# A change to a kernel

A Trainium2 kernel in Tile for eight cores. Each change is traced through the code before it is run; then its result is given, and at the end why.

## The inputs

From the reference program:

~~~python
kernel_name = 'mk_prb_d2_jaxref_r8_1374e3'
~~~

The reference program's inputs, by name, type and shape, before any split over the cores:

~~~text
L0_attn_x: bfloat16 [32, 256, 128]
L0_attn_W_qkv: bfloat16 [128, 384]
L0_attn_W_out: bfloat16 [128, 128]
L0_ffn_router_w: bfloat16 [64, 128]
L0_ffn_e_bias: bfloat16 [64]
L0_ffn_Wg: bfloat16 [64, 128, 64]
L0_ffn_Wu: bfloat16 [64, 128, 64]
L0_ffn_Wd: bfloat16 [64, 64, 128]
L0_ffn_SWg: bfloat16 [128, 128]
L0_ffn_SWu: bfloat16 [128, 128]
L0_ffn_SWd: bfloat16 [128, 128]
L1_attn_Wq: bfloat16 [128, 128]
L1_attn_bq: bfloat16 [128]
L1_attn_Wk: bfloat16 [128, 128]
L1_attn_bk: bfloat16 [128]
L1_attn_Wv: bfloat16 [128, 128]
L1_attn_bv: bfloat16 [128]
L1_attn_Wm1: bfloat16 [256, 128]
L1_attn_bm1: bfloat16 [128]
L1_attn_Wm2: bfloat16 [128, 128]
L1_attn_bm2: bfloat16 [128]
L1_attn_Wo: bfloat16 [256, 128]
L1_attn_bo: bfloat16 [128]
L1_ffn_gate_w: bfloat16 [8, 128]
L1_ffn_w1: bfloat16 [8, 256, 128]
L1_ffn_w2: bfloat16 [8, 128, 256]
L1_ffn_w3: bfloat16 [8, 256, 128]
~~~

## The kernel

This version passes the check below.

~~~python
import contextlib
import numpy as np
import ml_dtypes
import concourse.bass as bass
import concourse.tile as tile
from concourse import mybir
BF = mybir.dt.bfloat16
HF = mybir.dt.float16
I32 = mybir.dt.int32
U16 = mybir.dt.uint16
F32 = mybir.dt.float32
ACT = mybir.ActivationFunctionType
ALU = mybir.AluOpType
AX = mybir.AxisListType
def input_shard_spec():
    eight = (("core_a", "core_b", "hbm"), None, None)
    return {"L0_attn_x": eight, "L0_ffn_Wg": eight, "L0_ffn_Wu": eight, "L0_ffn_Wd": eight,
            "L1_ffn_w1": eight, "L1_ffn_w2": eight, "L1_ffn_w3": eight}
def _constants():
    P = np.arange(128)
    ident = np.eye(128, dtype=np.float32)
    blk = (P[:, None] // 8 == P[None, :] // 8).astype(np.float32)
    M2 = np.arange(256)
    caus = np.concatenate([np.where(M2[None, :] > 2 * P[:, None] + a, -1e30, 0.0) for a in range(2)], 1).astype(np.float32)
    inv = (1.0 / 500000.0 ** (np.arange(0, 8, 2, dtype=np.float32) / 8)).astype(np.float32)
    t = np.arange(256, dtype=np.float32)
    fr = t[:, None] * inv[None, :]
    emb = np.concatenate([fr, fr], -1)
    cos, sin = np.cos(emb), np.sin(emb)
    sc = 8.0 ** -0.5
    order = np.concatenate([2 * P, 2 * P + 1])
    cosq = np.tile(cos[order].T, (16, 1)) * sc
    sinq = np.tile(sin[order].T, (16, 1)) * sc
    ctk = cos.reshape(128, 16)
    stk = sin.reshape(128, 16)
    blkc = (P[:, None] // 8 == np.arange(16)[None, :]).astype(np.float32)
    cat = np.concatenate([ident, blk, blkc, cosq, sinq, ctk, stk], 1).astype(np.float16)
    E = np.arange(64)
    same = (E[:, None] % 2 == E[None, :] % 2).astype(np.float32)
    lower = same * (E[None, :] < E[:, None])
    rows = E[None, :].repeat(64, 0)
    cols = np.stack([32.0 * E, 64.0 * (E // 2), E % 2], 1)
    sort = np.concatenate([same, lower, cols, rows], 1).astype(np.float16)
    return np.concatenate([ident, caus], 1).astype(ml_dtypes.bfloat16), cat, sort
def kernel(tc, ins, outs):
    nc = tc.nc
    V, S, G, T, SY = nc.vector, nc.scalar, nc.gpsimd, nc.tensor, nc.sync
    out = outs[0]
    cb_np, ch_np, cs_np = _constants()
    constb = nc.inline_tensor(cb_np, name="kconstb")
    consth = nc.inline_tensor(ch_np, name="kconsth")
    consts_ = nc.inline_tensor(cs_np, name="kconsts")
    NCONST = ch_np.shape[1]
    coef_dr = nc.dram_tensor("coef_dr", [2, 64, 512], HF)
    gate_dr = nc.dram_tensor("gate_dr", [8, 1024], HF)
    ET = mybir.EngineType
    MAIN = 20
    CH = 4
    NQ = 6
    with (
        tc.tile_pool(name="w", bufs=1) as wp,
        tc.tile_pool(name="a", bufs=1) as ap_,
        tc.tile_pool(name="r", bufs=2) as rp,
        tc.tile_pool(name="r4", bufs=7) as r4,
        tc.tile_pool(name="cbp", bufs=7) as cbp,
        tc.tile_pool(name="sgp", bufs=4) as sgp,
        tc.tile_pool(name="bp", bufs=3) as bp,
        tc.tile_pool(name="ps", bufs=6, space=bass.MemoryType.PSUM) as pp,
        tc.tile_pool(name="pa", bufs=1, space=bass.MemoryType.PSUM) as pa,
    ):
        cnt = [0]
        def ps(shape=(128, 512), dt=F32):
            cnt[0] += 1
            return pp.tile(list(shape), dt, tag="ps", name=f"ps{cnt[0]}")
        def st(pool, shape, dt=HF, name=None, tag=None):
            cnt[0] += 1
            kw = {"tag": tag} if tag else {}
            return pool.tile(list(shape), dt, name=name or f"t{cnt[0]}", **kw)
        S.preload_act_table_set("natural_log_exp_and_others")
        x_sb = st(wp, [128, 8, 128], BF, name="x_sb")
        xr = ins["L0_attn_x"][:, :, :].rearrange("b (p h) d -> p b (h d)", p=128)
        cbf = st(wp, [128, 640], BF, name="cbf")
        rw_sb = st(wp, [64, 128], BF, name="rw_sb")
        eb_sb = st(wp, [128, 64], BF, name="eb_sb")
        ebc = st(wp, [64, 1], BF, name="ebc")
        csr = st(wp, [64, cs_np.shape[1]], name="csr")
        wqkv = st(wp, [128, 384], BF, name="wqkv")
        cst = st(wp, [128, NCONST], name="cst")
        SY.dma_start(out=x_sb[:, 0:4, :].rearrange("p (b h) d -> p b (h d)", b=2), in_=xr[:, 0:2, :])
        S.dma_start(out=ebc[:], in_=ins["L0_ffn_e_bias"][:].unsqueeze(1))
        SY.dma_start(out=rw_sb[:], in_=ins["L0_ffn_router_w"][:, :])
        S.dma_start(out=cbf[:, 0:128], in_=constb[:, 0:128])
        SY.dma_start(out=eb_sb[:], in_=ins["L0_ffn_e_bias"][:].unsqueeze(0).to_broadcast([128, 64]))
        S.dma_start(out=csr[:], in_=consts_[:, :])
        SY.dma_start(out=x_sb[:, 4:8, :].rearrange("p (b h) d -> p b (h d)", b=2), in_=xr[:, 2:4, :])
        swg, swu, swd = (st(wp, [128, 128], BF, name=n) for n in ("swg", "swu", "swd"))
        wout = st(wp, [128, 128], BF, name="wout")
        wg, wu = (st(bp, [128, 64, 64], BF, tag="big", name=n) for n in ("wg", "wu"))
        wd = st(bp, [128, 32, 128], BF, tag="big", name="wd")
        wsh = [st(wp, [128, 512], BF, name=f"wsh{k}", tag=f"wsh{k}") for k in range(3)]
        bcol = st(wp, [128, 4], BF, name="bcol")
        bo_sb = st(wp, [1, 128], BF, name="bo_sb")
        gw_sb = st(wp, [8, 128], BF, name="gw_sb")
        sq = {}
        for n in ("Wq", "Wk", "Wv", "Wm2"):
            sq[n] = st(wp, [128, 128], BF, name=n)
        for n in ("Wm1", "Wo"):
            sq[n] = st(wp, [128, 2, 128], BF, name=n)
        def mid_loads():
            SY.dma_start(out=swg[:], in_=ins["L0_ffn_SWg"][:, :])
            SY.dma_start(out=swu[:], in_=ins["L0_ffn_SWu"][:, :])
            SY.dma_start(out=swd[:], in_=ins["L0_ffn_SWd"][:, :])
            SY.dma_start(out=wout[:], in_=ins["L0_attn_W_out"][:, :])
        def late_loads():
            SY.dma_start(out=cbf[:, 128:640], in_=constb[:, 128:640])
            SY.dma_start(out=gw_sb[:], in_=ins["L1_ffn_gate_w"][:, :])
            for n in ("Wq", "Wk", "Wv", "Wm2"):
                SY.dma_start(out=sq[n][:], in_=ins["L1_attn_" + n][:, :])
            for n in ("Wm1", "Wo"):
                SY.dma_start(out=sq[n][:], in_=ins["L1_attn_" + n][:, :].rearrange("(a p) d -> p a d", p=128))
            for j, n in enumerate(("bq", "bv", "bm1", "bm2")):
                SY.dma_start(out=bcol[:, j:j + 1], in_=ins["L1_attn_" + n][:].unsqueeze(1))
            SY.dma_start(out=bo_sb[:], in_=ins["L1_attn_bo"][:].unsqueeze(0))
        l1rs = st(wp, [128, 1536], BF, name="l1rs", tag="l1rs")
        l1raw = l1rs[:, 0:768].rearrange("p (k f) -> p k f", k=3)
        l1sh = l1rs[:, 768:1536]
        l1w = st(wp, [128, 8, 768], BF, name="l1w")
        def l1_loads():
            for k, n in enumerate(("w1", "w3")):
                SY.dma_start(out=l1raw[:, k, :], in_=ins["L1_ffn_" + n][0, :, :].rearrange("(p a) d -> p (a d)", a=2))
            SY.dma_start(out=l1raw[:, 2, :], in_=ins["L1_ffn_w2"][0, :, :])
        def l1_transpose():
            p = ps((128, 6, 128), BF)
            for q in range(6):
                k, aa = q // 2, q % 2
                T.transpose(p[:, q, :], l1raw[:, k, 128 * aa:128 * aa + 128] if k < 2 else l1raw[:, 2, aa::2], ident)
            S.copy(l1sh, p[:].rearrange("p q f -> p (q f)"))
        def l1_gather():
            with tc.collective(replica_groups=[list(range(8))], shared_outs=[l1w[:]], sems=1) as cc:
                (recv,) = cc.sems
                cc.remote_dma_broadcast_einops(l1w[:], l1sh, remote_sem=recv, repeat="R p f -> S p R f")
                cc.wait_inc(recv, 16, acquire=[l1w[:]])
        def l1_w(e, k, aa):
            return l1w[:, e, 256 * k + 128 * aa:256 * k + 128 * aa + 128]
        ident = cbf[:, 0:128]
        caus = cbf[:, 128:640]
        idh = cst[:, 0:128]
        blkc = cst[:, 128:272]
        cosq = cst[:, 272:528]
        sinq = cst[:, 528:784]
        ctk = cst[:, 784:800].rearrange("p (a j) -> p a j", a=2)
        stk = cst[:, 800:816].rearrange("p (a j) -> p a j", a=2)
        same, lower = csr[:, 0:64], csr[:, 64:128]
        ecol, dcol, parc = csr[:, 128:129], csr[:, 129:130], csr[:, 130:131]
        iota64 = csr[:, 131:195]
        def load_shards():
            for k, n in enumerate(("Wg", "Wu")):
                SY.dma_start(out=wsh[k][:].rearrange("p (e i) -> p e i", e=8), in_=ins["L0_ffn_" + n][:, :, :].rearrange("e h i -> h e i"))
            SY.dma_start(out=wsh[2][:].rearrange("p (s h) -> p s h", s=4), in_=ins["L0_ffn_Wd"][:, :, :].rearrange("(s b) i h -> (b i) s h", b=2))
            SY.dma_start(out=cst[:], in_=consth[:, :])
            SY.dma_start(out=wqkv[:], in_=ins["L0_attn_W_qkv"][:, :])
        def gather_weights(k):
            full = (wg, wu, wd)[k][:].rearrange("p a b -> p (a b)").rearrange("p (r f) -> p r f", r=8)
            with tc.collective(replica_groups=[list(range(8))], shared_outs=[full], sems=1) as cc:
                (recv,) = cc.sems
                cc.remote_dma_broadcast_einops(full, wsh[k][:], remote_sem=recv, repeat="R p f -> S p R f")
                cc.wait_inc(recv, 16, acquire=[full])
        load_shards()
        for k in range(3):
            gather_weights(k)
        accs = [pa.tile([128, 4, 128], F32, name=f"acc{z}") for z in range(2)]
        zrow = st(wp, [1, 640], BF, name="zrow")
        G.memset(zrow[:], 0.0)
        ones1 = st(wp, [1, 128], name="ones1")
        G.memset(ones1[:], 1.0)
        onec = st(wp, [128, 1], name="onec")
        G.memset(onec[:], 1.0)
        epsc = st(wp, [128, 4], F32, name="epsc")
        G.memset(epsc[:, 2:3], -1e-6)
        G.memset(epsc[:, 3:4], 1e-6)
        G.memset(epsc[:, 0:1], 1e-5)
        G.memset(epsc[:, 1:2], -1.0)
        def accmm(i, lhsT, rhs):
            return T.matmul(accs[i // 4][:, i % 4, :], lhsT, rhs, start=False, stop=True, skip_group_check=True)
        for hb in range(2):
            T.matmul(accs[hb][:], zrow[:, 512:640], zrow[:, 0:512], start=True, stop=True, skip_group_check=True)
        rst = st(ap_, [64, 6], F32, name="rst")
        rmv = st(ap_, [64, 2], F32, name="rmv")
        V.bn_stats(rst[:], rw_sb[:])
        V.bn_aggr(rmv[:], rst[:])
        rwh, rwl = st(ap_, [64, 128], BF, name="rwh"), st(ap_, [64, 128], BF, name="rwl")
        V.tensor_scalar(rwh[:], rw_sb[:], rmv[:, 0:1], None, ALU.subtract)
        V.scalar_tensor_tensor(rwl[:], rw_sb[:], rmv[:, 0:1], rwh[:], ALU.subtract, ALU.subtract)
        p = ps((128, 2, 64), BF)
        T.transpose(p[:, 0, :], rwh[:], ident[0:64, 0:64])
        T.transpose(p[:, 1, :], rwl[:], ident[0:64, 0:64])
        rwT = st(ap_, [128, 2, 64], BF, name="rwT")
        S.copy(rwT[:], p[:])
        stt = st(ap_, [128, 8, 6], F32, name="bst")
        mv = st(ap_, [128, 8, 2], F32, name="mv")
        rstd = st(ap_, [128, 8], F32, name="rstd")
        lnv = st(ap_, [128, 8], F32, name="lnv")
        nmr = st(ap_, [128, 8], F32, name="nmr")
        nrs = st(ap_, [128, 8], F32, name="nrs")
        xn = st(ap_, [128, 8, 128], name="xn")
        xT = st(ap_, [128, 8, 128], BF, name="xT")
        xnT = st(ap_, [128, 1024], name="xnT")
        for hb in range(2):
            i4 = slice(4 * hb, 4 * hb + 4)
            p = ps((128, 4, 128), BF)
            for i in range(4 * hb, 4 * hb + 4):
                T.transpose(p[:, i - 4 * hb, :], x_sb[:, i, :], ident)
            S.copy(xT[:, i4, :], p[:])
        plog = ps((128, 8, 64))
        def ln0a(hb):
            i4 = slice(4 * hb, 4 * hb + 4)
            R4 = range(4 * hb, 4 * hb + 4)
            for i in R4:
                V.bn_stats(stt[:, i, :], x_sb[:, i, :])
            for i in R4:
                V.bn_aggr(mv[:, i, :], stt[:, i:i + 1, :])
            S.activation(lnv[:, i4], mv[:, i4, 1], ACT.Ln, bias=epsc[:, 0:1])
            S.activation(rstd[:, i4], lnv[:, i4], ACT.Exp, scale=-0.5)
            V.tensor_scalar(nrs[:, i4], rstd[:, i4], -1.0, None, ALU.mult)
            for i in R4:
                for j in range(2):
                    T.matmul(plog[:, i, :], xT[:, i, :], rwT[:, j, :], start=(j == 0), stop=(j == 1))
        def ln0b(hb, act):
            i4 = slice(4 * hb, 4 * hb + 4)
            R4 = range(4 * hb, 4 * hb + 4)
            V.tensor_tensor(nmr[:, i4], nrs[:, i4], mv[:, i4, 0], ALU.mult)
            for i in R4:
                if i % 4 < act:
                    S.activation(xn[:, i, :], x_sb[:, i, :], ACT.Identity, bias=nmr[:, i:i + 1], scale=rstd[:, i:i + 1])
                else:
                    V.tensor_scalar(xn[:, i, :], x_sb[:, i, :], mv[:, i, 0:1], rstd[:, i:i + 1], ALU.subtract, ALU.mult)
            p = ps((128, 4, 128), HF)
            for i in R4:
                T.transpose(p[:, i - 4 * hb, :], xn[:, i, :], idh)
            S.copy(xnT[:, 512 * hb:512 * hb + 512], p[:].rearrange("p a b -> p (a b)"))
        perm = idx = rrow = None
        def rank_experts():
            nonlocal perm, idx, rrow
            ebf = st(wp, [64, 1], F32, name="ebf")
            V.tensor_copy(ebf[:], ebc[:])
            parf = st(wp, [64, 1], F32, name="parf")
            V.tensor_copy(parf[:], parc)
            rk = st(wp, [64, 2], F32, name="rk")
            tmpr = st(wp, [64, 2, 64], name="tmpr")
            V.scalar_tensor_tensor(tmpr[:, 0, :], eb_sb[0:64, :], ebf[:], same, ALU.is_gt, ALU.mult, accum_out=rk[:, 0:1])
            V.scalar_tensor_tensor(tmpr[:, 1, :], eb_sb[0:64, :], ebf[:], lower, ALU.is_equal, ALU.mult, accum_out=rk[:, 1:2])
            rank = st(wp, [64, 1], F32, name="rank")
            V.tensor_tensor(rank[:], rk[:, 0:1], rk[:, 1:2], ALU.add)
            slotv = st(wp, [64, 1], F32, name="slotv")
            V.scalar_tensor_tensor(slotv[:], rank[:], 2.0, parf[:], ALU.mult, ALU.add)
            rank1 = st(wp, [64, 1], name="rank1")
            V.tensor_scalar(rank1[:], rank[:], 1.0, None, ALU.add)
            perm = st(wp, [64, 64], name="perm")
            V.tensor_scalar(perm[:], iota64, slotv[:], None, ALU.is_equal)
            yield
            pg_ = st(wp, [64, 4, 8, 16], name="pg_")
            V.tensor_copy(pg_[:], perm[:].rearrange("p (c j) -> p c j", c=4).unsqueeze(2).to_broadcast([64, 4, 8, 16]))
            pd_ = st(wp, [64, 2, 2, 4, 16], name="pd_")
            for b in range(2):
                V.tensor_copy(pd_[:, :, b, :, :], perm[:].rearrange("p (k s b) -> p k s b", k=2, b=2)[:, :, :, b].unsqueeze(2).to_broadcast([64, 2, 4, 16]))
            pidx = ps((128, 6))
            for c in range(4):
                T.matmul(pidx[:, c:c + 1], pg_[:, c, :, :].rearrange("p g j -> p (g j)"), ecol, start=True, stop=True)
            for c in range(2):
                T.matmul(pidx[:, 4 + c:5 + c], pd_[:, c, :, :, :].rearrange("p b g j -> p (b g j)"), dcol, start=True, stop=True)
            prow = ps((1, 64))
            T.matmul(prow[:], rank1[:], idh[0:64, 0:64], start=True, stop=True)
            yield
            idx = st(wp, [128, 4, 2], U16, name="idx")
            V.tensor_copy(idx[:, 0:2, :].rearrange("p a b -> p (a b)"), pidx[:, 0:4])
            V.tensor_copy(idx[:, 2:4, 0], pidx[:, 4:6])
            V.tensor_scalar(idx[:, 2:4, 1], pidx[:, 4:6], 32.0, None, ALU.add)
            rrow = st(wp, [1, 64], F32, name="rrow")
            V.tensor_copy(rrow[:], prow[:])
            yield
        ws = [[None] * 2 for _ in range(3)]
        def sort_weights(k, q):
            raw = (wg, wu, wd)[k]
            t = st(wp, [128, 32, 64], BF, name=f"ws{k}{q}")
            ws[k][q] = t
            r_ = raw[:].bitcast(F32)
            if k == 2:
                r_ = r_.rearrange("p s (q d) -> p (s q) d", q=2)
            G.indirect_copy(t[:].bitcast(F32), r_, idx[:, (2 if k == 2 else 0) + q, :], True)
        def pair_w(s):
            q, j = s // 16, s % 16
            return (ws[0][q][:, 2 * j:2 * j + 2, :].rearrange("p a b -> p (a b)"),
                    ws[1][q][:, 2 * j:2 * j + 2, :].rearrange("p a b -> p (a b)"),
                    ws[2][q][:].rearrange("p (q s) d -> p s q d", q=2)[:, j, :, :])
        coefs, coefTs, kreg = [], [None, None], [None, None]
        def router(hb):
            i4 = slice(4 * hb, 4 * hb + 4)
            sc = st(rp, [128, 4, 64], F32, tag="sc")
            for j in range(4):
                S.activation(sc[:, j, :], plog[:, 4 * hb + j, :], ACT.Exp, scale=nrs[:, 4 * hb + j:4 * hb + j + 1])
            S.activation(sc[:], sc[:], ACT.Ln, bias=1.0)
            S.activation(sc[:], sc[:], ACT.Exp, scale=-1.0)
            yield
            sfc = st(rp, [128, 4, 64], F32, tag="sfc")
            V.tensor_tensor(sfc[:], sc[:], eb_sb[:].unsqueeze(1).to_broadcast([128, 4, 64]), ALU.add)
            yield
            sv = sfc[:].rearrange("p t (g k) -> p (t g) k", k=8)
            h4, l4 = st(rp, [128, 32, 4], F32, tag="h4"), st(rp, [128, 32, 4], F32, tag="l4")
            V.tensor_tensor(h4[:], sv[:, :, 0:4], sv[:, :, 4:8], ALU.max)
            yield
            V.tensor_tensor(l4[:], sv[:, :, 0:4], sv[:, :, 4:8], ALU.min)
            yield
            h2, l2 = st(rp, [128, 32, 2], F32, tag="rh2"), st(rp, [128, 32, 2], F32, tag="rl2")
            V.tensor_tensor(h2[:], h4[:, :, 0:2], h4[:, :, 2:4], ALU.min)
            yield
            V.tensor_tensor(l2[:], l4[:, :, 0:2], l4[:, :, 2:4], ALU.max)
            yield
            V.tensor_tensor(l2[:], l2[:], h2[:], ALU.max)
            yield
            V.tensor_tensor(h2[:], h4[:, :, 0:2], h4[:, :, 2:4], ALU.max)
            yield
            g1, g2 = st(rp, [128, 32], F32, tag="g1"), st(rp, [128, 32], F32, tag="g2")
            V.tensor_tensor(g1[:], h2[:, :, 0], h2[:, :, 1], ALU.min)
            yield
            V.tensor_tensor(g2[:], l2[:, :, 0], l2[:, :, 1], ALU.max)
            yield
            V.tensor_tensor(g2[:], g2[:], g1[:], ALU.max)
            yield
            V.tensor_tensor(g1[:], h2[:, :, 0], h2[:, :, 1], ALU.max)
            yield
            gs = st(rp, [128, 4, 8], F32, tag="gs")
            V.tensor_tensor(gs[:].rearrange("p t g -> p (t g)"), g1[:], g2[:], ALU.add)
            yield
            gm8 = st(rp, [128, 4, 8], F32, tag="gm8")
            for j in range(4):
                V.max(gm8[:, j, :], gs[:, j, :])
            yield
            gmask = st(rp, [128, 32], F32, tag="gmask")
            V.tensor_tensor(gmask[:].rearrange("p (t g) -> p t g", g=8), gs[:], gm8[:, :, 3:4].to_broadcast([128, 4, 8]), ALU.is_ge)
            yield
            V.tensor_tensor(sv, sv, gmask[:].unsqueeze(2).to_broadcast([128, 32, 8]), ALU.mult)
            yield
            em8 = st(rp, [128, 4, 8], F32, tag="em8")
            rep = st(rp, [128, 4, 64], F32, tag="rep")
            ssum = st(rp, [128, 4], F32, tag="ssum")
            for j in range(4):
                V.max(em8[:, j, :], sfc[:, j, :])
            yield
            for j in range(4):
                V.match_replace(rep[:, j, :], em8[:, j, :], sfc[:, j, :], -1e30)
            yield
            for j in range(4):
                V.scalar_tensor_tensor(sc[:, j, :], rep[:, j, :], -1e29, sc[:, j, :], ALU.is_le, ALU.mult, accum_out=ssum[:, j:j + 1])
            yield
            V.tensor_scalar(ssum[:], ssum[:], 1e-20, 0.4, ALU.add, ALU.mult)
            yield
            V.reciprocal(ssum[:], ssum[:])
            yield
            coef = st(rp, [128, 4, 64], tag="coef")
            V.tensor_tensor(coef[:], sc[:], ssum[:].unsqueeze(2).to_broadcast([128, 4, 64]), ALU.mult)
            yield
            p = ps((64, 4, 128), HF)
            for j in range(4):
                T.transpose(p[:, j, :], coef[:, j, :], idh)
            pk = ps((1, 64))
            for j in range(4):
                T.matmul(pk[:], onec[:], coef[:, j, :], start=(j == 0), stop=(j == 3))
            ct = st(ap_, [64, 512], name=f"coefT{hb}")
            S.copy(ct[:], p[:].rearrange("p a b -> p (a b)"))
            coefTs[hb] = ct
            kv_ = st(rp, [1, 64], F32, tag="kv_")
            V.scalar_tensor_tensor(kv_[:], pk[:], 0.0, rrow[:], ALU.is_gt, ALU.mult)
            km = st(rp, [1, 1], F32, tag="km")
            V.tensor_reduce(km[:], kv_[:], AX.X, ALU.max)
            ki = st(ap_, [1, 1], I32, name=f"ki{hb}")
            V.tensor_copy(ki[:], km[:])
            kreg[hb] = ki
            yield
        cbt = {}
        def cb_view(hb, s):
            return cbt[(hb, s // CH)][:, s % CH, :]
        def cb_load(eng, hb, c0, n, dst):
            for b in range(2):
                src = coef_dr[hb, :, :].rearrange("(s b) t -> b s t", b=2)[b, c0:c0 + n, :].unsqueeze(0).to_broadcast([64, n, 512])
                eng.dma_start(out=dst[64 * b:64 * b + 64, 0:n, :], in_=src)
        def coef_dma(hb):
            p = ps((64, 512))
            T.matmul(p[:], perm[:], coefTs[hb][:], start=True, stop=True)
            cs_ = st(ap_, [64, 512], name=f"coefS{hb}")
            S.copy(cs_[:], p[:])
            SY.dma_start(out=coef_dr[hb, :, :], in_=cs_[:])
        def cb_main(hb, lo, hi):
            for c in range(lo, hi):
                t = cbt[(hb, c)] = st(cbp, [128, CH, 512], tag="cb", name=f"cb{hb}{c}")
                cb_load(SY, hb, CH * c, CH, t)
        wrot = st(ap_, [128, 256], BF, name="wrot")
        a = wrot[:].rearrange("p (h j) -> p h j", j=8)
        bsrc = wqkv[:, 0:256].rearrange("p (h j) -> p h j", j=8)
        G.tensor_scalar(a[:, :, 0:4], bsrc[:, :, 4:8], -1.0, None, ALU.mult)
        G.tensor_copy(a[:, :, 4:8], bsrc[:, :, 0:4])
        kf = st(ap_, [128, 2, 8, 128], name="kf")
        vo = st(ap_, [128, 8, 144], name="vo")
        G.memset(vo[:, :, 128:144], 1.0)
        qf = st(ap_, [128, 2, 1024], name="qf")
        lastexp = [None]
        def feat(fe, fr, u1, u2, tags):
            x0 = st(rp, [128, 512], tag=tags[0])
            V.tensor_tensor(x0[:], u1[:], u2[:], ALU.add)
            xm = st(rp, [128, 512], tag=tags[1])
            V.tensor_scalar(xm[:], x0[:], 0.0, None, ALU.min)
            lastexp[0] = S.activation(fe, xm[:], ACT.Exp)
            S.activation(fr, x0[:], ACT.Relu)
        def attn0(hb):
            i4 = slice(4 * hb, 4 * hb + 4)
            pk, pkr, pv = ps((128, 4, 128)), ps((128, 4, 128)), ps((128, 4, 128))
            for j in range(4):
                i = 4 * hb + j
                lt = xnT[:, 128 * i:128 * i + 128]
                T.matmul(pk[:, j, :], lt, wqkv[:, 128:256], start=True, stop=True)
                T.matmul(pkr[:, j, :], lt, wrot[:, 128:256], start=True, stop=True)
                T.matmul(pv[:, j, :], lt, wqkv[:, 256:384], start=True, stop=True)
            S.copy(vo[:, i4, 0:128], pv[:])
            pq, pqr = ps(), ps()
            T.matmul(pq[:], wqkv[:, 0:128], xnT[:, 512 * hb:512 * hb + 512], start=True, stop=True)
            T.matmul(pqr[:], wrot[:, 0:128], xnT[:, 512 * hb:512 * hb + 512], start=True, stop=True)
            q16 = [st(r4, [128, 512], tag="h") for _ in range(2)]
            S.copy(q16[0][:], pq[:])
            S.copy(q16[1][:], pqr[:])
            yield
            t1, t2 = st(rp, [128, 512], tag="rt1"), st(rp, [128, 512], tag="rt2")
            for tt, pz, tb in ((t1, pk, ctk), (t2, pkr, stk)):
                for b2 in range(2):
                    V.tensor_tensor(
                        tt[:, 256 * b2:256 * b2 + 256].rearrange("p (a h j) -> p a h j", a=2, j=8),
                        pz[:, 2 * b2:2 * b2 + 2, :].rearrange("p a (h j) -> p a h j", j=8),
                        tb.unsqueeze(2).to_broadcast([128, 2, 16, 8]), ALU.mult)
            yield
            feat(*(kf[:, z, i4, :].rearrange("p a b -> p (a b)") for z in range(2)), t1, t2, ("rx0", "rex"))
            t1, t2 = st(rp, [128, 512], tag="rt1"), st(rp, [128, 512], tag="rt2")
            for tt, pz, tb in ((t1, q16[0][:], cosq), (t2, q16[1][:], sinq)):
                V.tensor_tensor(tt[:].rearrange("p (b t) -> p b t", b=2), pz.rearrange("p (b t) -> p b t", b=2),
                                tb.unsqueeze(1).to_broadcast([128, 2, 256]), ALU.mult)
            yield
            feat(*(qf[:, z, 512 * hb:512 * hb + 512] for z in range(2)), t1, t2, ("u16", "onT"))
            yield
        def attn0_tail(hb):
            pkv = ps((128, 2, 144))
            for b2 in range(2):
                for j in range(4):
                    i = 4 * hb + 2 * b2 + j // 2
                    T.matmul(pkv[:, b2, :], kf[:, j % 2, i, :], vo[:, i, :], start=(j == 0), stop=(j == 3))
            kvm = st(rp, [128, 2, 144], tag="kvm")
            V.tensor_tensor(kvm[:], pkv[:], blkc.unsqueeze(1).to_broadcast([128, 2, 144]), ALU.mult)
            yield
            yield
            pn, pd = ps((128, 4, 128)), ps((128, 4, 16))
            for dst, cols in ((pd, slice(128, 144)), (pn, slice(0, 128))):
                for j in range(4):
                    for z in range(2):
                        qs = qf[:, z, 512 * hb + 128 * j:512 * hb + 128 * j + 128]
                        T.matmul(dst[:, j, :], qs, kvm[:, j // 2, cols], start=(z == 0), stop=(z == 1))
            dm = st(rp, [128, 4, 16], F32, tag="dm")
            V.tensor_scalar(dm[:], pd[:], 1e-6, None, ALU.max)
            V.reciprocal(dm[:], dm[:])
            yield
            on = st(rp, [128, 4, 128], tag="on")
            V.tensor_tensor(on[:].rearrange("p a (h j) -> p a h j", j=8), pn[:].rearrange("p a (h j) -> p a h j", j=8),
                            dm[:].unsqueeze(3).to_broadcast([128, 4, 16, 8]), ALU.mult)
            yield
            yield
            p = ps((128, 4, 128), HF)
            for j in range(4):
                T.transpose(p[:, j, :], on[:, j, :], idh)
            onT = st(rp, [128, 4, 128], tag="onT")
            S.copy(onT[:], p[:])
            yield
            yield
            for j in range(4):
                accmm(4 * hb + j, onT[:, j, :], wout[:])
            yield
        mulc = [0]
        lastmm, lastb, lastcm, lastsilu = [None], [None], [None], [None]
        def behind(last, f):
            if last[0] is None:
                f()
            else:
                with tc.issue_after(last[0]):
                    f()
        def mul_eng(frac):
            mulc[0] += frac
            if mulc[0] >= 1:
                mulc[0] -= 1
                return G
            return V
        class Unit:
            def __init__(self, w, rhs, base, cbv=None, frac=0.0, nat=False, pre=None, ev=False):
                self.w, self.rhs, self.base, self.cbv, self.frac, self.nat, self.pre, self.ev = w, rhs, base, cbv, frac, nat, pre, ev
            def a1(self):
                if self.pre:
                    self.pre()
                lg, lu, self.wd = self.w()
                rg, ru = self.rhs()
                pg, pu = ps(), ps()
                T.matmul(pg[:], lg, rg, start=True, stop=True)
                lastmm[0] = T.matmul(pu[:], lu, ru, start=True, stop=True).ins
                sg = st(sgp, [128, 512], tag="sg")
                lastsilu[0] = S.activation(sg[:], pg[:], ACT.Silu).ins
                if self.ev:
                    u16 = st(rp, [128, 512], tag="u16")
                    S.copy(u16[:], pu[:])
                    pu = u16
                self.pu, self.sg = pu, sg
            def a2(self):
                self.h = st(r4, [128, 512], tag="h")
                V.tensor_tensor(self.h[:], self.pu[:], self.sg[:], ALU.mult)
            def a3(self):
                if self.cbv is not None:
                    h2_ = st(r4, [128, 512], tag="h2")
                    eng = mul_eng(self.frac)
                    m = eng.tensor_tensor(h2_[:], self.h[:], self.cbv(), ALU.mult)
                    if eng is V:
                        lastcm[0] = m.ins
                    self.h = h2_
            def b(self):
                lastb[0] = unit_b(self.h, self.wd, self.base, self.nat)
        def unit_b(h, wdn, base, nat=False):
            for j in range(4):
                c0 = 256 * (j // 2) + j % 2
                m = accmm(base + j, h[:, c0:256 * (j // 2) + 256:2] if nat else h[:, 128 * j:128 * j + 128], wdn)
            return m.ins
        def xh(hb):
            return xnT[:, 512 * hb:512 * hb + 512]
        def shared0(hb):
            return Unit(lambda: (swg[:], swu[:], swd[:]), lambda: (xh(hb), xh(hb)), 4 * hb)
        def routed0(hb, s, cbv, frac, ev=False):
            return Unit(lambda: pair_w(s), lambda: (xh(hb), xh(hb)), 4 * hb, cbv, frac, ev=ev)
        def step(fillers):
            while fillers:
                try:
                    hp = fillers[0].__name__ in ("ln1", "gate")
                    with tc.high_priority() if hp else contextlib.nullcontext():
                        with contextlib.ExitStack() as order:
                            for last in (lastmm, lastsilu):
                                if last[0] is not None:
                                    order.enter_context(tc.issue_after(last[0]))
                            next(fillers[0])
                    return
                except StopIteration:
                    fillers.pop(0)
        def drain(fillers):
            while fillers:
                step(fillers)
        carry, npipe = [], [0]
        def pipe(unit, pend, lag=5):
            pend.append(unit)
            if pend[-1]:
                behind(lastb, pend[-1].a1)
            if len(pend) > 1 and pend[-2]:
                behind(lastcm, pend[-2].a2)
            if len(pend) > 2 and pend[-3]:
                pend[-3].a3()
            while len(pend) > lag:
                u = pend.pop(0)
                if u:
                    u.b()
        def run_units(units, fillers=(), rest=True, flush=True, pend=None, first=False):
            pend = carry if pend is None else pend
            lists = [f if isinstance(f, list) else [f] for f in fillers]
            lastmm[0] = lastb[0] = lastcm[0] = lastsilu[0] = None
            for u in units:
                if first:
                    for f in lists:
                        step(f)
                npipe[0] += first
                pipe(u, pend, 4 if npipe[0] > 20 else 5)
                if not first:
                    for f in lists:
                        step(f)
            if flush:
                while any(pend):
                    pipe(None, pend)
                    for f in lists:
                        step(f)
                pend.clear()
            if rest:
                for f in lists:
                    drain(f)
        cxx = st(wp, [128, CH, 512], name="cxx")
        sgx, hx = (st(wp, [128, 512], name=n, tag=t) for n, t in (("sgx", "wsh0"), ("hx", "wsh1")))
        def chunks(hb):
            n = kreg[hb]
            K = nc.values_load(n[0:1, 0:1], min_val=0, max_val=32, engines=[ET.PE, ET.Activation, ET.DVE, ET.Pool])
            pgx, pux = ps(), ps()
            def extra(c0):
                if c0 >= 32:
                    return
                with tc.If(K > c0):
                    cb_load(G, hb, c0, CH, cxx)
                    for s in range(c0, c0 + CH):
                        lg, lu, ld = pair_w(s)
                        T.matmul(pgx[:], lg, xh(hb), start=True, stop=True)
                        T.matmul(pux[:], lu, xh(hb), start=True, stop=True)
                        S.activation(sgx[:], pgx[:], ACT.Silu)
                        V.tensor_tensor(hx[:], pux[:], sgx[:], ALU.mult)
                        V.tensor_tensor(hx[:], hx[:], cxx[:, s - c0, :], ALU.mult)
                        unit_b(hx, ld, 4 * hb)
                    extra(c0 + CH)
            extra(MAIN)
        sqT = fold = bqk = bm1f = bh = bl = gwT = None
        def prep_small():
            nonlocal sqT, fold, bqk, bm1f, bh, bl, gwT
            p = ps((128, 4, 128), BF)
            for j, n in enumerate(("Wq", "Wk", "Wv", "Wm2")):
                T.transpose(p[:, j, :], sq[n][:], ident)
            yield
            sqT = st(wp, [128, 4, 128], BF, name="sqT")
            S.copy(sqT[:], p[:])
            p = ps((128, 4, 128))
            T.matmul(p[:, 0, :], sqT[:, 0, :], sqT[:, 1, :], start=True, stop=True)
            T.matmul(p[:, 1, :], sqT[:, 2, :], sq["Wo"][:, 1, :], start=True, stop=True)
            T.matmul(p[:, 2, :], sqT[:, 3, :], sq["Wo"][:, 0, :], start=True, stop=True)
            T.matmul(p[:, 3, 0:1], sqT[:, 1, :], bcol[:, 0:1], start=True, stop=True)
            yield
            fold = st(wp, [128, 3, 128], name="fold")
            S.copy(fold[:, 0:2, :], p[:, 0:2, :])
            S.mul(fold[:, 2, :], p[:, 2, :], 0.25)
            bqk = st(wp, [128, 1], F32, name="bqk")
            V.tensor_copy(bqk[:], p[:, 3, 0:1])
            bm1f = st(wp, [128, 1], F32, name="bm1f")
            V.tensor_copy(bm1f[:], bcol[:, 2:3])
            p = ps((1, 128))
            T.matmul(p[:], bcol[:, 3:4], sq["Wo"][:, 0, :], start=True, stop=False)
            T.matmul(p[:], bcol[:, 1:2], sq["Wo"][:, 1, :], start=False, stop=False)
            T.matmul(p[:], ones1[:, 0:1], bo_sb[:], start=False, stop=True)
            bh, bl = st(wp, [1, 128], name="bh"), st(wp, [1, 128], name="bl")
            V.tensor_copy(bh[:], p[:])
            V.tensor_tensor(bl[:], p[:], bh[:], ALU.subtract)
            p = ps((128, 8), BF)
            T.transpose(p[:], gw_sb[:], ident[0:8, 0:8])
            gwT = st(wp, [128, 8], BF, name="gwT")
            V.tensor_copy(gwT[:], p[:])
            yield
        x1T = st(ap_, [128, 4, 260], name="x1T")
        G.memset(x1T[:, :, 0:4], 0.0)
        xn1 = st(ap_, [128, 8, 128], name="xn1")
        mhalf = st(wp, [128, 4], F32, name="mhalf")
        G.memset(mhalf[:], -0.5)
        def x1tile(i):
            return x1T[:, i // 2, 4 + i % 2:260:2]
        def x1half(hb, w=0):
            return x1T[:, 2 * hb:2 * hb + 2, 4 - w:260 - w]
        def ln1(hb):
            acc = accs[hb]
            st1 = st(rp, [128, 4, 6], F32, tag="st1")
            mv1 = st(rp, [128, 4, 2], F32, tag="mv1")
            for i in range(4):
                V.bn_stats(st1[:, i, :], acc[:, i, :])
            for i in range(4):
                V.bn_aggr(mv1[:, i, :], st1[:, i:i + 1, :])
            ve = st(rp, [128, 4], F32, tag="ve")
            V.tensor_scalar(ve[:], mv1[:, :, 1], 1e-5, None, ALU.add)
            ngm = st(rp, [128, 4], F32, tag="ngm")
            V.tensor_scalar(ngm[:], mv1[:, :, 0], -1.0, None, ALU.mult)
            rs1 = st(rp, [128, 4], F32, tag="rs1")
            G.tensor_tensor(rs1[:], ve[:], mhalf[:], ALU.pow)
            nb1 = st(rp, [128, 4], F32, tag="nb1")
            G.tensor_tensor(nb1[:], ngm[:], rs1[:], ALU.mult)
            yield
            yield
            yield
            for i in range(4):
                o = xn1[:, 4 * hb + i, :]
                if i < 2:
                    S.activation(o, acc[:, i, :], ACT.Identity, bias=nb1[:, i:i + 1], scale=rs1[:, i:i + 1])
                else:
                    V.tensor_scalar(o, acc[:, i, :], mv1[:, i, 0:1], rs1[:, i:i + 1], ALU.subtract, ALU.mult)
            yield
            yield
            p = ps((128, 4, 128), HF)
            for j in range(4):
                T.transpose(p[:, j, :], xn1[:, 4 * hb + j, :], idh)
            S.copy(x1T[:, 2 * hb:2 * hb + 2, 4:260].rearrange("p b (c t) -> p b t c", t=2), p[:].rearrange("p (b t) c -> p b t c", b=2))
            yield
        gbs, gTs = [None, None], [None, None]
        def gate(hb):
            pgt = ps((128, 4, 8))
            for i in range(4):
                T.matmul(pgt[:, i, :], x1tile(4 * hb + i), gwT[:], start=True, stop=True)
            yield
            lg = st(rp, [128, 4, 8], F32, tag="lg")
            V.tensor_copy(lg[:], pgt[:])
            gm = st(rp, [128, 4, 8], F32, tag="gm")
            for i in range(4):
                V.max(gm[:, i, :], lg[:, i, :])
            th = st(rp, [128, 4], F32, tag="th")
            V.tensor_tensor(th[:], gm[:, :, 1], gm[:, :, 0], ALU.subtract)
            yield
            S.activation(th[:], th[:], ACT.Tanh, scale=0.5)
            yield
            w2_ = st(rp, [128, 4], F32, tag="w2_")
            V.tensor_scalar(w2_[:], th[:], 0.5, 0.5, ALU.mult, ALU.add)
            c1 = st(rp, [128, 4, 8], F32, tag="c1")
            c2 = st(rp, [128, 4, 8], F32, tag="c2")
            V.tensor_tensor(c1[:], lg[:], gm[:, :, 0:1].to_broadcast([128, 4, 8]), ALU.is_ge)
            V.tensor_tensor(c1[:], c1[:], th[:].unsqueeze(2).to_broadcast([128, 4, 8]), ALU.mult)
            V.tensor_tensor(c2[:], lg[:], gm[:, :, 1:2].to_broadcast([128, 4, 8]), ALU.is_ge)
            V.tensor_tensor(c2[:], c2[:], w2_[:].unsqueeze(2).to_broadcast([128, 4, 8]), ALU.mult)
            gwt = st(rp, [128, 4, 8], tag="gwt")
            V.tensor_tensor(gwt[:], c2[:], c1[:], ALU.subtract)
            yield
            if hb == 0:
                yield
            p = ps((8, 4, 128), HF)
            for i in range(4):
                T.transpose(p[:, i, :], gwt[:, i, :], idh)
            gT = st(rp, [8, 512], tag="gT")
            S.copy(gT[:].rearrange("p (b c t) -> p b t c", b=2, t=2), p[:].rearrange("p (b t) c -> p b t c", b=2))
            gTs[hb] = gT
            if hb == 0:
                yield
            gbs[hb] = st(bp, [128, 8, 512], tag="big", name=f"gb{hb}")
            SY.dma_start(out=gate_dr[:, 512 * hb:512 * hb + 512], in_=gT[:])
            for c in range(2):
                SY.dma_start(out=gbs[hb][:, 4 * c:4 * c + 4, :],
                             in_=gate_dr[4 * c:4 * c + 4, 512 * hb:512 * hb + 512].unsqueeze(0).to_broadcast([128, 4, 512]))
            yield
        isd = float(1.0 / np.sqrt(128.0))
        qp = st(ap_, [128, 1024], name="qp")
        vp = st(ap_, [128, 8, 128], name="vp")
        def attn1(hb):
            p = ps()
            T.matmul(p[:], fold[:, 0, :], x1half(hb), start=True, stop=True)
            S.activation(qp[:, 512 * hb:512 * hb + 512], p[:], ACT.Identity, bias=bqk[:])
            p = ps((128, 4, 128))
            for j in range(4):
                b, c = 2 * hb + j // 2, j % 2
                T.matmul(p[:, j, :], x1T[:, b, 4 + 128 * c:132 + 128 * c], fold[:, 1, :], start=True, stop=True)
            S.copy(vp[:, 4 * hb:4 * hb + 4, :], p[:])
            yield
            yield
            m8 = st(rp, [128, 4, 8], F32, tag="m8")
            regs = []
            for b in (2 * hb, 2 * hb + 1):
                if not regs:
                    scs = st(cbp, [128, 4, 256], F32, tag="cb", name=f"scs{hb}")
                psc = ps((128, 2, 256))
                for a in range(2):
                    rg = psc[:, a, :]
                    T.matmul(rg, qp[:, 256 * b + a:256 * b + 256:2], x1T[:, b, 4:260], start=True, stop=False, skip_group_check=True)
                    T.matmul(rg, ident, caus[:, 256 * a:256 * a + 256], start=False, stop=True, skip_group_check=True)
                    regs.append(scs[:, len(regs), :])
                S.copy(scs[:, len(regs) - 2:len(regs), :], psc[:])
            for k_, rg in enumerate(regs):
                V.max(m8[:, k_, :], rg)
            yield
            nm = st(rp, [128, 4], F32, tag="nm")
            V.tensor_scalar(nm[:], m8[:, :, 0], -isd, None, ALU.mult)
            yield
            exs, rsum = [], st(rp, [128, 4], F32, tag="rsum")
            for k_, rg in enumerate(regs):
                ex = st(rp, [128, 256], F32, tag=("rt1", "rt2", "rx0", "rx1")[k_])
                S.activation(ex[:], rg, ACT.Exp, bias=nm[:, k_:k_ + 1], scale=isd)
                exs.append(ex)
            pbs = []
            yield
            for k_, rg in enumerate(regs):
                V.scalar_tensor_tensor(exs[k_][:], rg, m8[:, k_, 7:8], exs[k_][:], ALU.is_ge, ALU.mult, accum_out=rsum[:, k_:k_ + 1])
            V.reciprocal(rsum[:], rsum[:])
            yield
            for bb in range(2):
                pb = st(rp, [128, 2, 256], tag="rex")
                for a in range(2):
                    k_ = 2 * bb + a
                    V.tensor_scalar(pb[:, a, :], exs[k_][:], rsum[:, k_:k_ + 1], None, ALU.mult)
                pbs.append(pb)
            yield
            yield
            for bb in range(2):
                b = 2 * hb + bb
                p = ps((128, 2, 2, 128), HF)
                for a in range(2):
                    for c in range(2):
                        T.transpose(p[:, a, c, :], pbs[bb][:, a, 128 * c:128 * c + 128], idh)
                pT = st(rp, [128, 2, 2, 128], tag="kvm")
                S.copy(pT[:], p[:])
                pbs[bb] = pT
            yield
            yield
            for bb in range(2):
                b = 2 * hb + bb
                for a in range(2):
                    for c in range(2):
                        accmm(2 * b + a, pbs[bb][:, a, c, :], vp[:, 2 * b + c, :])
            yield
            for z in (bh, bl):
                T.matmul(accs[hb][:], ones1[:], z[:].unsqueeze(1).to_broadcast([1, 4, 128]), start=False, stop=True, skip_group_check=True)
            yield
        lBs = []
        def local1(hb):
            if not lBs:
                lBs.append(st(wp, [128, 4, 260], name="lB", tag="l1rs"))
                G.memset(lBs[0][:, :, 0:4], 0.0)
            lB = lBs[0]
            pA, pB = ps(), ps()
            T.matmul(pA[:], sq["Wm1"][:, 0, :], x1half(hb), start=True, stop=True)
            T.matmul(pB[:], sq["Wm1"][:, 1, :], x1half(hb), start=True, stop=True)
            lA = st(rp, [128, 2, 256], tag="u16")
            S.activation(lA[:], pA[:].rearrange("p (b t) -> p b t", b=2), ACT.Identity, bias=bm1f[:])
            S.copy(lB[:, 2 * hb:2 * hb + 2, 4:260], pB[:].rearrange("p (b t) -> p b t", b=2))
            yield
            yield
            zs, sws = {}, {}
            for n in range(1, 12):
                if n <= 4:
                    zs[n] = st(r4, [128, 2, 256], tag="h2")
                    G.tensor_tensor(zs[n][:], lA[:], lB[:, 2 * hb:2 * hb + 2, 4 - n:260 - n], ALU.add)
                if n - 4 in zs:
                    sws[n - 4] = st(r4, [128, 512], tag="h2")
                    S.activation(sws[n - 4][:], zs[n - 4][:].rearrange("p b t -> p (b t)"), ACT.Silu)
                if n - 7 in sws:
                    unit_b(sws[n - 7], fold[:, 2, :], 4 * hb, True)
                yield
        def gather(hb):
            y = st(ap_, [128, 4, 128], BF, name=f"y{hb}")
            V.tensor_copy(y[:], accs[hb][:])
            every = st(bp, [128, 8, 512], BF, tag="big", name=f"every{hb}")
            with tc.collective(replica_groups=[list(range(8))], shared_outs=[every[:]], sems=1) as cc:
                (recv,) = cc.sems
                cc.remote_dma_broadcast_einops(every[:], y[:].rearrange("p a b -> p (a b)"), remote_sem=recv, repeat="R p f -> S p R f")
                cc.wait_inc(recv, 16, acquire=[every[:]])
            ov = out[:, :, :].rearrange("(r z b) (p h) d -> z p r b (h d)", z=2, b=2, p=128)
            for r in range(8):
                SY.dma_start(out=ov[hb][:, r, :, :], in_=every[:, r, :].rearrange("p (b d) -> p b d", b=2))
        def gather_quarter(b):
            y = st(ap_, [128, 2, 128], BF, name=f"y{b}")
            V.tensor_copy(y[:], accs[b // 2][:, 2 * (b % 2):2 * (b % 2) + 2, :])
            every = st(bp, [128, 8, 256], BF, tag="big", name=f"every{b}")
            with tc.collective(replica_groups=[list(range(8))], shared_outs=[every[:]], sems=1) as cc:
                (recv,) = cc.sems
                cc.remote_dma_broadcast_einops(every[:], y[:].rearrange("p a b -> p (a b)"), remote_sem=recv, repeat="R p f -> S p R f")
                cc.wait_inc(recv, 16, acquire=[every[:]])
            ov = out[:, :, :].rearrange("(r q) (p h) d -> q p r (h d)", q=4, p=128)
            for c in range(2):
                (S if c == 1 and b == 3 else SY).dma_start(out=ov[b][:, 4 * c:4 * c + 4, :], in_=every[:, 4 * c:4 * c + 4, :])
        class Half(Unit):
            def __init__(self, e, aa, b):
                self.e, self.aa, self.bt = e, aa, b
            def a1(self):
                e, aa, b = self.e, self.aa, self.bt
                if aa == 0:
                    for z in range(3):
                        mkxc(b // 2, e + z, V)
                p = ps((128, 2, 256))
                T.matmul(p[:, 0, :], l1_w(e, 0, aa), x1T[:, b, 4:260], start=True, stop=True)
                lastmm[0] = T.matmul(p[:, 1, :], l1_w(e, 1, aa), allxc[b // 2][e][:, b % 2, :], start=True, stop=True).ins
                sg = st(sgp, [128, 256], tag="sg")
                lastsilu[0] = S.activation(sg[:], p[:, 0, :], ACT.Silu).ins
                self.p, self.sg = p, sg
            def a2(self):
                self.h = st(r4, [128, 256], tag="h")
                V.tensor_tensor(self.h[:], self.p[:, 1, :], self.sg[:], ALU.mult)
            def a3(self):
                pass
            def b(self):
                for a in range(2):
                    m = accmm(2 * self.bt + a, self.h[:, a::2], l1_w(self.e, 2, self.aa))
                lastb[0] = m.ins
        def alternate(*gs):
            gs = list(gs)
            while gs:
                for g in list(gs):
                    try:
                        next(g)
                    except StopIteration:
                        gs.remove(g)
        PAD = {ET.Pool}
        ALLM = {ET.Pool, ET.PE, ET.Activation, ET.DVE}
        W = (5, 13, 33, 24, 36, 41)
        def wait(n):
            for _ in range(n):
                yield
        allxc = [{}, {}]
        def mkxc(hb, e, eng):
                xcs = allxc[hb]
                if e < 8 and e not in xcs:
                    xc = st(r4, [128, 2, 256], tag="xc")
                    eng.tensor_tensor(xc[:], x1half(hb), gbs[hb][:, e, :].rearrange("p (b t) -> p b t", b=2), ALU.mult)
                    xcs[e] = xc
        def moe1(hb, pool_from):
            xcs = allxc[hb]
            def mk(e, aa):
                def pre():
                    if hb == 1:
                        mkxc(hb, e + aa, V)
                    elif aa == 0:
                        for z in range(3):
                            mkxc(hb, e + z, V if (e + z) % 2 == pool_from else G)
                return Unit(lambda: (l1_w(e, 0, aa), l1_w(e, 1, aa), l1_w(e, 2, aa)), lambda: (x1half(hb), xcs[e][:]),
                            4 * hb, nat=True, pre=pre)
            return [mk(e, aa) for e in range(8) for aa in range(2)]
        with tc.manual_schedule(engines=PAD):
            ln0a(0)
            rk_ = rank_experts()
            next(rk_)
            r0, r1 = router(0), router(1)
            next(r0)
            ln0a(1)
            next(rk_)
            next(r1)
            ln0b(0, 1)
            next(rk_)
            a0, a1 = attn0(0), attn0(1)
            l1_loads()
            for _ in range(6):
                next(r0)
            ln0b(1, 1)
            next(a0)
            for q in range(2):
                for k in range(3):
                    sort_weights(k, q)
            l1_transpose()
            l1_gather()
            alternate(r0, a0, a1)
            coef_dma(0)
            mid_loads()
            cb_main(0, 0, 5)
            for i in range(8):
                accmm(i, xT[:, i, :], ident)
            late_loads()
            def route1():
                yield from r1
                coef_dma(1)
                cb_main(1, 0, 2)
                yield
            rt = [route1()]
            with tc.issue_after(lastexp[0].ins):
                run_units([shared0(0), shared0(1)] + [routed0(0, s, (lambda s=s: cb_view(0, s)), 0.6 if s > 4 else 0.0, s % 3 == 0) for s in range(MAIN)],
                          [[attn0_tail(0), attn0_tail(1), prep_small()], rt, rt], flush=False)
        cb_main(1, 2, 5)
        chunks(0)
        chunks(1)
        def pre_xc(hb, n):
            prev = None
            for e in range(n + 1):
                if prev is not None:
                    xc = allxc[hb][e - 1] = st(r4, [128, 2, 256], tag="xc")
                    V.tensor_tensor(xc[:], x1half(hb), prev[:], ALU.mult)
                if e < n:
                    prev = ps((128, 2, 256))
                    T.matmul(prev[:], idh[0:8, e:e + 1].to_broadcast([8, 128]), gTs[hb][:], start=True, stop=True)
                yield
        f0 = [wait(W[0]), ln1(0), gate(0)]
        g0 = [wait(W[1]), attn1(0)]
        h0 = [wait(W[2]), local1(0)]
        f1 = [wait(W[3]), ln1(1), gate(1), pre_xc(1, 3)]
        g1 = [wait(W[4]), attn1(1)]
        h1 = [wait(W[5]), local1(1)]
        m0, m1 = moe1(0, 1), moe1(1, 1)
        ha, hc = ([Half(n // 2, n % 2, b) for n in range(16 - NQ, 16)] for b in (2, 3))
        with tc.manual_schedule(engines=ALLM):
            run_units([routed0(1, s, (lambda s=s: cb_view(1, s)), (0.4 if s < 8 else 0.6) if s < 16 else 0.0) for s in range(MAIN)] + m0 + m1[:10],
                      [f0, g0, h0, f1, g1, h1], rest=False, first=True, flush=False)
            drain(f0)
            drain(g0)
            drain(h0)
        gather(0)
        with tc.manual_schedule(engines=ALLM):
            run_units(m1[10:16 - NQ] + ha + hc[:5], [f1, g1, h1], flush=False, first=True)
        gather_quarter(2)
        with tc.manual_schedule(engines=ALLM):
            run_units(hc[5:])
        gather_quarter(3)
~~~

## The check

Each version is built for the chip and then run in the instruction-level simulator with its race detector on. The run must end, and the outputs must be finite and agree with the reference within bounds. A version can fail by a data race, a semaphore race, a deadlock, NaN or inf, wrong values, a read of memory that it has not written, or a refusal by the build. The simulator fills memory that was never written with NaN and refuses most reads of bytes that still belong to an earlier tile. Tile gives a tile its slot at its first write; tiles of one tag take their slots in the order in which the code first writes them, while other ready work may be reordered; a deadlock over slots is found when the kernel is built.

## Change 1, to the kernel above

~~~diff
--- before.py
+++ after.py
@@ -875,7 +875,7 @@
                         gs.remove(g)
         PAD = {ET.Pool}
         ALLM = {ET.Pool, ET.PE, ET.Activation, ET.DVE}
-        W = (5, 13, 33, 24, 36, 41)
+        W = (5, 13, 20, 24, 38, 31)
         def wait(n):
             for _ in range(n):
                 yield
~~~

### Trace

1. One hunk: `W = (5, 13, 33, 24, 36, 41)` becomes `(5, 13, 20, 24, 38, 31)`. Three delays move: W[2] for `local1(0)` (33 to 20), W[4] for `attn1(1)` (36 to 38), W[5] for `local1(1)` (41 to 31). Touched by the moved code: `x1T`, `accs`, `lB` (tag `l1rs`), tags `u16`, `h2`, `ps`, `cb`, `rt1`..`rex`, `kvm`. No shape or semaphore is edited.

2. Clock. With `first=True`, each unit first steps the lists f0, g0, h0, f1, g1, h1, then pipes. `wait(n)` uses steps 1..n, and step n+1 pops it and runs the next generator's first segment in the same step. Phase one has 20+16+10 = 46 units.

3. Is `x1T` written before the earlier `local1` reads it? `ln1` writes it in its 6th segment. For half 0, W[0]=5, so segments run at steps 6..11 and `x1T` is written at 11; `local1(0)` starts at 21. For half 1, W[3]=24, so segments run at 25..30 and the write is at 30; `local1(1)` starts at 32. Two steps of margin in traced order, so a tracked read-after-write dependency exists in both cases. `attn1(1)` starts at 39.

4. Does an early addition corrupt what `ln1` reads from `accs`? `local1` has segment one, an empty one, then n=1..11. For half 0, n falls on step 22+n, and the first `unit_b` (n=8) is step 30; `ln1(0)` reads `accs[0]` at 6 and 9. For half 1, n falls on 33+n, so the first `unit_b` is step 41, after `ln1(1)` reads at 25 and 28. Routed unit 20 of half 1 is popped at call 24 (lag 4 after call 20), so step 25 still sees the full sum.

5. Tag `h2`, 7 slots: does overlap with routed units create a cycle under the fixed order of `ALLM`? Routed unit u writes at call u+2; unit 19 is read at call 23 and unit 20 at call 24. Number unit 20's tile 0: zs1..zs4 are 1..4 (steps 23..26), sws1..sws4 are 5..8 (27..30). sws2 needs unit 19's slot, sws3 (step 29) needs unit 20's, and sws4 (step 30) needs zs1's, read at 27. Everything is read earlier.

6. For half 1, zs1' (tile 9, step 34) needs zs2, read at 28; zs4' (tile 12, step 37) needs sws1, read by `unit_b` at 30; sws4' (tile 16, step 41) needs zs1' (tile 9), read at 38; sws3' (tile 15, step 40) needs sws4, read at 33. MoE units have no `cbv`, so they take no `h2` tile. No later-traced reader is awaited.

7. Tag `ps`, 6 slots. `pA` and `pB` are allocated and evacuated by `S.activation` and `S.copy` within one segment. At step 21 the preceding unit holds one `pu`, and `attn1(0)` (14..25) is in an empty segment. At step 32 `gate(1)` copies out `pgt` first, because f1 is stepped before h1. `pre_xc` holds one `prev` over steps 36 to 39; tile six later than any such `prev` comes after its read. At step 39 f1 reads the last `prev` before `attn1(1)` allocates. Closed by counting.

8. `lB` reuses slot `l1rs`: 4·260·2 = 2080 B inside 3072 B. Could its memset at step 21 meet a live tile? The old readers, `l1_transpose` and `l1_gather`, are traced in the earlier block, so their release precedes. Columns 0:4 are memset for all four batches at first use, which is still `local1(0)`; columns 4:260 are copied per half before the shifted reads. `lA` on `u16` (2 slots) lives at 21..26 and 32..37; phase-one routed units do not set `ev`.

9. `attn1(1)` moved later: segments at 39..50. `scs1` on `cb` (7 slots) is tile 11, needing tile 4, a half-0 coefficient chunk read earlier. rt/rex/kvm tiles were last used by `attn1(0)`, finished at 25. Its `accmm` is step 49 and the bias matmuls step 50, inside the second call (11 units, steps 47..57), before `gather_quarter(2)`.

10. Do sums arrive before the gathers? `local1(0)` ends at 33, ahead of `gather(0)`; `local1(1)` ends at 44. An exhausted list makes `step` return at once, and `drain` is then a no-op. `fold`, `bm1f` and `sqT` come from `prep_small`, drained in the earlier `run_units` with `rest` at its default.

11. Weighing: no fault found. The riskiest new access is `x1half(1)` in `local1(1)` at step 32, closed by `S.copy(x1T[:, 2 * hb:2 * hb + 2, 4:260]...` at step 30. The additions only change order in an fp32 sum. The forecast is a pass.

Verdict before the run: it passes the check (chance of passing: 94 in 100).

### Result

The version passed the check.

## Why change 1 passed

A near version deadlocked:

~~~text
concourse.bass_interp.DeadlockException: Deadlock detected!
Tile t569_2107 (needed by I-2108, InstActivation from kernel.py::819) is waiting for a slot of tag 'h2' of pool 'r4' (bufs=7); all of that tag's slots are held by t536_2015, t544_2040, t549_2054, t551_2058, t556_2072, t559_2078, t564_2092.
Tile ps587_2161 (needed by I-2163, InstMatmult from kernel.py::504) is waiting for a slot of tag 'ps' of pool 'ps' (bufs=6); all of that tag's slots are held by ps570_2109, ps571_2110, ps577_2127, ps578_2128, ps584_2143, ps585_2149.
If the tiles on a line above must be live at the same time, raise bufs= for their tag or give some of them another tag.
[cut]
~~~

From that version to this one:

~~~diff
--- before.py
+++ after.py
@@ -876,5 +876,5 @@
         PAD = {ET.Pool}
         ALLM = {ET.Pool, ET.PE, ET.Activation, ET.DVE}
-        W = (5, 13, 33, 24, 37, 31)
+        W = (5, 13, 20, 24, 38, 31)
         def wait(n):
             for _ in range(n):
~~~

The version holds because its two `local1` generators never interleave their writes to tag `h2` of pool `r4`, which has seven slots. Each generator writes `zs1` to `zs4`, then `sws1` to `sws4`; each `sws` activation reads the `zs` it replaces and needs a new slot while that tile is still live.

`local1(0)` with W[2] = 20 runs n = 1..11 at steps 23..33, and `local1(1)` with W[5] = 31 at 34..44. Every slot reused was read in an earlier step.

The near version has W[2] = 33, so half 0 runs n at 36..46, overlapping half 1's 34..44. The `h2` writes then go zs1', zs2', zs1, zs3', zs2, zs4', zs3 (half 1 primed; `h0` steps before `h1`). At step 38 `S.activation(sws[n - 4][:], ...)` for half 1 needs an eighth slot, while the oldest, zs1', is its own input. That fits the message: `t569_2107`, needed by an InstActivation, with seven tiles held. The `ps` line follows from it: its six held tiles are numbered after `t569`, and their readers are, or wait on, ScalarE instructions that stand behind the blocked activation in the fixed order. The deciding rule is that a slot frees only after its tile's last read, while tiles of one tag take their slots in the order in which the code first writes them. W[4], 37 to 38, plays no part in the `h2` count. Overlap alone is not the fault: the starting kernel's `n` loops, at 36..46 and 44..54, overlap too, but half 0's last `h2` write there is at 43, before half 1's first.

The trace in hindsight. The forecast was right. Steps 5 and 6 decided it: numbering the `h2` tiles shows sws4 (tile 8, step 30) reusing zs1's slot, read at 27, and zs1' (tile 9, step 34) reusing zs2's, read at 28. These recount correctly. Step 3's two steps of margin are half 1's alone; half 0 has ten. The trace did not say in words that the halves' `n` loops are disjoint, but its 33 and 34 show it. The pass settles the doubts on `ps`, `lB` and the `x1T` reads for the simulator; nothing was run on a chip.

To carry over. When delays of interleaved generators that share a tag change, list that tag's first writes in step order and check that no instruction needs a new slot while its own input is the oldest of `bufs` live tiles.
